# A change to a kernel

A Trainium2 kernel in raw Bass. Each change is traced through the code before it is run; then its result is given, and at the end why.

## The kernel

This version passes the check below. Parts that the changes do not touch are left out, as marked.

~~~python
import numpy as np
import concourse.bass as bass
from concourse import mybir
from contextlib import ExitStack
def preln_attention_ffn(nc: bass.Bass, x_d, wqkv_d, bqkv_d, wout_d, bout_d, relk_d, relv_d, relvc_d, alphas_d,
                        wffn_d, bffn_d, lorab_d, out_d):
    f32, bf16 = mybir.dt.float32, mybir.dt.bfloat16
    ALU, ACT = mybir.AluOpType, mybir.ActivationFunctionType
    AX = mybir.AxisListType
    B, N, DIM = x_d.shape
    P = 128
    VOCAB, DH = relv_d.shape
    MAXREL = (VOCAB - 1) // 2
    NP = wqkv_d.shape[1] // (3 * P)
    ORDER = alphas_d.shape[1] // NP
# ... lines 16 to 18 left out
    E_ = 8
    R_ = lorab_d.shape[0] // E_
    SCALING = 16 / R_
    EPS = 1e-5
    T = N // P
    TILES = B * T
    PAIRS = B * NP
    HEADS = 2 * PAIRS
# ... lines 27 to 29 left out
    WIN = 192
    FILL = MAXREL - 1
    DYN = P + FILL
# ... lines 33 to 39 stand in the diff
    ctx = ExitStack()
    with ctx:
        def sb(name, shape, dt=f32):
            return ctx.enter_context(nc.sbuf_tensor(name, shape, dt))
        def sem(name):
            return ctx.enter_context(nc.semaphore(name))
        ident = sb("ident", [P, P])
        ones = sb("ones", [P, P])
        mask = sb("mask", [P, 2, T, MAXREL])
# ... lines 49 to 51 left out
        relv = sb("relv", [P, T, DH])
        edge = sb("edge", [P, T, DH])
        clipv = sb("clipv", [P, DH])
# ... lines 55 to 62 left out
        bout = sb("bout", [P, DIM])
        wffn = sb("wffn", [P, FFN])
        bffn = sb("bffn", [P, FFN])
# ... lines 66 to 68 left out
        mv = sb("mv", [P, TILES, 2])
        std = sb("std", [P, TILES])
        rstd = sb("rstd", [P, TILES])
# ... lines 72 to 75 left out
        v_sb = [sb(f"v_sb{i}", [P, T, P]) for i in range(2)]
# ... lines 77 to 86 left out
        a_sb = [sb(f"a_sb{i}", [P, T, N]) for i in range(3)]
        aT = [sb(f"aT{i}", [P, 2, T, N]) for i in range(4)]
        clip = [sb(f"clip{i}", [P, 2, T, MAXREL]) for i in range(2)]
        diag = [sb(f"diag{i}", [P, 2, T, P]) for i in range(2)]
        diagT = [sb(f"diagT{i}", [P, 2, T, P]) for i in range(2)]
        r1T = [sb(f"r1T{i}", [P, N]) for i in range(3)]
        r2T = [sb(f"r2T{i}", [P, N]) for i in range(2)]
        r3T = [sb(f"r3T{i}", [P, N]) for i in range(2)]
        rows = [sb(f"rows{i}", [P, 2, T, P]) for i in range(2)]
# ... lines 96 to 101 stand in the diff
        ginv = sb("ginv", [P, TILES])
        gbf = sb("gbf", [P, TILES, E_], bf16)
        z_sb = sb("z_sb", [P, TILES, E_, R_])
        zT = sb("zT", [P, B, P])
        def pb(name):
            return ctx.enter_context(nc.psum_tensor(name, [P, 512], f32))
        ps_qk, ps_p0, ps_p1, ps_s0, ps_s1, ps_a, ps_d, ps_y = (
# ... lines 109 to 118 stand in the diff
        made, scratch_zero = sem("made"), sem("scratch_zero")
        relk_done, cols_done, relv_done = sem("relk_done"), sem("cols_done"), sem("relv_done")
        alpha_exp, alpha_done, wk_done = sem("alpha_exp"), sem("alpha_done"), sem("wk_done")
        dve_p, row_stats, var_done, std_done = sem("dve_p"), sem("row_stats"), sem("var_done"), sem("std_done")
        xn_done, xnT_ready, xnT_saved = sem("xn_done"), sem("xnT_ready"), sem("xnT_saved")
        qk_ready, qk_saved, q0_ready = sem("qk_ready"), sem("qk_saved"), sem("q0_ready")
        p_ready, band_saved, band_filled = sem("p_ready"), sem("band_saved"), sem("band_filled")
        band_out = [sem(f"band_out{i}") for i in range(4)]
        skew_in = [sem(f"skew_in{i}") for i in range(4)]
        s_ready, s_saved, s_added = sem("s_ready"), sem("s_saved"), sem("s_added")
        top_step, nmax_done = sem("top_step"), sem("nmax_done")
        limit_done, ramp_done, pen_added = sem("limit_done"), sem("ramp_done"), sem("pen_added")
        exp_done, rinv_done, normed = sem("exp_done"), sem("rinv_done"), sem("normed")
        diag_out = [sem(f"diag_out{i}") for i in range(DRING)]
        diag_in = [sem(f"diag_in{i}") for i in range(DRING)]
        t_ready, t_saved = sem("t_ready"), sem("t_saved")
        g_ready, g_saved, clipped = sem("g_ready"), sem("g_saved"), sem("clipped")
        v_ready, v_saved = sem("v_ready"), sem("v_saved")
# ... lines 137 to 145 stand in the diff
        by_done, warmed = sem("by_done"), sem("warmed")
        out_sent = sem("out_sent")
        block = ctx.enter_context(nc.Block())
        def on(p):
            return 0 <= p < PAIRS
        def past(p):
            return min(p + 1, PAIRS)
        def reach(eng, semaphore, value):
            if value > 0:
                eng.wait_ge(semaphore, value)
        def ring(eng, semaphores, i):
# ... lines 157 to 163 stand in the diff
        def _(sp):
            for g in range(GROUPS):
                sp.dma_start(x_sb[:, 4 * g:4 * g + 4, :], x_d[2 * g:2 * g + 2].rearrange("b (t p) d -> p (b t) d", p=P)
# ... lines 167 to 169 left out
            sp.dma_start(wqkv[:, 2:NP, :], wqkv_d[:, 2 * 3 * P:].rearrange("p (h c) -> p h c", h=NP - 2)).then_inc(w_in2, 16)
            sp.wait_ge(made, MADE)
# ... lines 172 to 239 left out
        def _(pool):
            nc.gpsimd.memset(ones[:], 1.0).then_inc(made, 1)
            nc.gpsimd.memset(zeros[:], 0.0).then_inc(made, 1)
            pool.wait_ge(made, 2)
            nc.gpsimd.affine_select(out=ident[:], in_=ones[:], compare_op=ALU.is_equal, fill=0.0, base=0,
                                    pattern=[[-1, P]], channel_multiplier=1).then_inc(made, 1)
            for h in range(2):
                nc.gpsimd.affine_select(out=mask[:, h, 0, :], in_=ones[:, 0:MAXREL], compare_op=ALU.is_ge, fill=0.0,
                                        base=-1, pattern=[[1, MAXREL]], channel_multiplier=-1).then_inc(made, 1)
                nc.gpsimd.affine_select(out=mask[:, h, 1, :], in_=ones[:, 0:MAXREL], compare_op=ALU.is_ge, fill=0.0,
                                        base=-1 - MAXREL, pattern=[[-1, MAXREL]], channel_multiplier=1).then_inc(made, 1)
            pool.wait_ge(made, 7)
# ... lines 252 to 257 stand in the diff
                pool.wait_ge(s_saved, g + 1)
                near = bass.AP(s_sb[g % 4][:].tensor, 0, [[T * N, P], [N + MAXREL, T], [1, WIN]])
                nc.gpsimd.tensor_tensor(near, near, skew[p % 2][:, g % 2, :, :], ALU.add).then_inc(s_added, 1)
            def negative_max(g):
                pool.wait_ge(top_step, 14 * g + 2)
                reach(pool, exp_done, T * (g - 1))
                nc.gpsimd.tensor_scalar(nmax[g % 2][:], top8[g % 2][:, :, 0], -1.0, 1.0, ALU.mult,
                                        ALU.mult).then_inc(nmax_done, 1)
            def scale_limit(g):
                pool.wait_ge(top_step, 14 * (g + 1))
                reach(pool, ramp_done, T * (g - 1))
                nc.gpsimd.tensor_scalar(limit[g % 2][:], top8[g % 2][:, :, TOPK - 1], STEEP, 1.0, ALU.mult,
                                        ALU.mult).then_inc(limit_done, 1)
# ... lines 271 to 275 left out
            def add_penalty(g):
                pool.wait_ge(ramp_done, T * (g + 1))
                nc.gpsimd.tensor_tensor(s_sb[g % 4][:], s_sb[g % 4][:], pen[g % 2][:], ALU.subtract).then_inc(pen_added, 1)
            def normalise(g):
                pool.wait_ge(rinv_done, g + 1)
                for t in range(T):
                    nc.gpsimd.tensor_scalar(a_sb[g % 3][:, t, :], a_sb[g % 3][:, t, :], rinv[g % 2][:, t:t + 1], 1.0,
                                            ALU.mult, ALU.mult).then_inc(normed, 1)
            def clip_block(p):
                pool.wait_ge(t_saved, 2 * p + 2)
                reach(pool, r1_ready, 2 * (p - 1))
                src = bass.AP(aT[p % 4][:].tensor, MAXREL, [[2 * T * N, P], [T * N, 2], [N + MAXREL, T], [1, MAXREL]])
                nc.gpsimd.tensor_tensor(clip[p % 2][:], src, mask[:], ALU.mult).then_inc(clipped, 1)
            def scale_wout(hp, a, e):
                pool.wait_ge(alpha_done, 1)
                pool.wait_ge(wout_in, 16 * 2)
# ... lines 292 to 297 stand in the diff
                if on(q - 2):
                    clip_block(q - 2)
                if on(q):
# ... lines 301 to 308 left out
                    normalise(2 * q - 1)
                if on(q):
                    scale_limit(2 * q)
# ... lines 312 to 317 stand in the diff
                    add_skew(2 * q + 2)
                if 1 <= q <= NP:
# ... lines 320 to 331 stand in the diff
            scale_limit(2 * q - 1)
            clip_block(q - 2)
            negative_max(2 * q)
            add_penalty(2 * q - 1)
            add_skew(2 * q + 1)
# ... lines 337 to 348 stand in the diff
                                        (bqkv[:], bqkv_d.rearrange("p (h c) -> p h c", h=NP), cols_in)):
                act.dma_start(dst, src).then_inc(semaphore, 16)
            act.wait_ge(var_done, 1)
            nc.scalar.activation(std[:, 0:4], mv[:, 0:4, 1], ACT.Sqrt).then_inc(std_done, 1)
            def save_xnT(g):
                act.wait_ge(xnT_ready, g + 1)
                nc.scalar.copy(xnT[:, g * 4 * P:(g + 1) * 4 * P], ps_y[:]).then_inc(xnT_saved, 1)
            def save_aT(g):
# ... lines 357 to 359 left out
                nc.scalar.copy(aT[p % 4][:, g % 2, :, :].rearrange("p c n -> p (c n)"), ps_a[:]).then_inc(t_saved, 1)
# ... lines 361 to 375 left out
            def save_queries(p):
                hp = p % NP
# ... lines 378 to 389 left out
            def save_band(p):
                for h in range(2):
                    ring(act, band_out, 2 * p + h - 4)
                    act.wait_ge(p_ready, 2 * p + h + 1)
                    nc.scalar.copy(band[p % 2][:, h, FILL:FILL + 2 * P], ps_p[h][:, 0:2 * P]).then_inc(band_saved, 1)
            def save_scores(p):
                for h in range(2):
                    act.wait_ge(s_ready, 2 * p + h + 1)
                    reach(act, exp_done, T * (2 * p + h - 3))
                    nc.scalar.copy(s_sb[(2 * p + h) % 4][:].rearrange("p t n -> p (t n)"), ps_s[h][:]).then_inc(s_saved, 1)
            def save_diagonals(p):
                act.wait_ge(g_ready, p + 1)
                reach(act, r1_ready, 2 * (p - 1))
                nc.scalar.copy(diagT[p % 2][:].rearrange("p h t n -> p (h t n)"), ps_d[:]).then_inc(g_saved, 1)
            def save_values(p):
# ... lines 405 to 416 stand in the diff
                reach(act, proj_done, p - 1)
                nc.scalar.copy(r2T[p % 2][:], ps_r2[:, 0:N]).then_inc(r2_saved, 1)
            def save_third(p):
                act.wait_ge(r3_ready, 2 * p + 2)
                reach(act, proj_done, p - 1)
                nc.scalar.copy(r3T[p % 2][:], ps_r3[:, 0:N]).then_inc(r3_saved, 1)
            def save_rows(q):
                i = q - 2
                a, e = (0 if on(q - 2) else 1), (2 if on(q - 3) else 1)
                act.wait_ge(rows_ready, i + 1)
                reach(act, r2_ready, 2 * (i - 1))
# ... lines 428 to 433 stand in the diff
                if on(q + 3):
                    save_queries(q + 3)
# ... lines 436 to 440 left out
                if on(q - 2):
                    save_diagonals(q - 2)
# ... lines 443 to 446 left out
                if on(q - 3):
                    save_second(q - 3)
# ... lines 449 to 455 stand in the diff
                    save_aT(2 * q - 1)
# ... lines 457 to 467 stand in the diff
            def save_zT(i, a, e):
                act.wait_ge(zT_ready, i + 1)
# ... lines 470 to 475 left out
            nc.scalar.activation(std[:, 4:TILES], mv[:, 4:TILES, 1], ACT.Sqrt).then_inc(std_done, 1)
# ... lines 477 to 483 left out
            act.wait_ge(relv_done, 2 * T + 1)
            for q in range(0, PAIRS):
# ... lines 486 to 526 stand in the diff
        def _(dve):
            steps = [0]
            def own(ins):
                steps[0] += 1
                ins.then_inc(dve_p, 1)
                dve.wait_ge(dve_p, steps[0])
            def moments(a, e):
                for i in range(a, e):
                    if i % 4 == 0:
                        dve.wait_ge(x_in[i // 4], 16)
                    nc.vector.bn_stats(stats[:, i, :], x_sb[:, i, :]).then_inc(row_stats, 1)
                for i in range(a, e):
                    dve.wait_ge(row_stats, a + i + 1)
# ... lines 540 to 595 left out
            def row_moments(b):
                n = 2 * TILES + 2 * T * b
                dve.wait_ge(y_done, b + 1)
                for t in range(T):
                    nc.vector.bn_stats(stats[:, T * b + t, :], y_sb[:, T * b + t, :]).then_inc(row_stats, 1)
                for t in range(T):
                    dve.wait_ge(row_stats, n + t + 1)
                    nc.vector.bn_aggr(mv[:, T * b + t, :], stats[:, T * b + t, :]).then_inc(row_stats, 1)
            def mask_last(g):
                dve.wait_ge(top_step, STEPS * (g + 1))
                dve.wait_ge(pen_added, g - 1)
                for t in range(T):
                    own(nc.vector.tensor_scalar(pen[g % 2][:, t, :], s_sb[g % 4][:, t, :], top8[g % 2][:, t, TOPK - 1:TOPK],
                                                PENALTY, ALU.is_lt, ALU.mult))
                nc.vector.tensor_tensor(s_sb[g % 4][:], s_sb[g % 4][:], pen[g % 2][:], ALU.subtract).then_inc(pen_added, 1)
            def normalise_last(g):
                dve.wait_ge(rinv_done, g + 1)
# ... lines 613 to 644 stand in the diff
                    dve.wait_ge(l_ready, T * i + t + 1)
                    nc.vector.tensor_tensor(o_sb[:, T * a + t:T * e:T, :],
                                            ps_l[T * i + t][:, 0:(e - a) * DIM].rearrange("p (i d) -> p i d", d=DIM),
                                            y_sb[:, T * a + t:T * e:T, :], ALU.add).then_inc(o_done, 1)
            for g in range(HEADS):
                top(g)
                if g == 0:
                    dve.wait_ge(alpha_exp, 1)
# ... lines 653 to 685 stand in the diff
            mm, transpose = nc.tensor.matmul, nc.tensor.transpose
            def normal_columns(g):
                pe.wait_ge(xn_done, 4 * (g + 1))
                reach(pe, xnT_saved, g)
                for i in range(4):
                    last = transpose(ps_y[:, i * P:(i + 1) * P], xn[:, 4 * g + i, :], ident[:])
                last.then_inc(xnT_ready, 1)
            def attention_columns(g):
                pe.wait_ge(normed, T * (g + 1))
                reach(pe, t_saved, g)
                for c in range(T):
                    for t in range(T):
                        last = transpose(ps_a[:, c * N + t * P:c * N + (t + 1) * P],
                                         a_sb[g % 3][:, t, c * P:(c + 1) * P], ident[:])
                last.then_inc(t_ready, 1)
            def queries_and_keys(p):
                b, hp = divmod(p, NP)
# ... lines 703 to 715 left out
            def values(p):
                b, hp = divmod(p, NP)
                pe.wait_ge(qk_saved, 2 * past(p + 4))
                reach(pe, v_saved, p)
                for c in range(T):
                    last = mm(ps_v[:, c * P:(c + 1) * P], xnT[:, b * N + c * P:b * N + (c + 1) * P],
                              wqkv[:, hp, 2 * P:3 * P], start=True, stop=True)
                last.then_inc(v_ready, 1)
            def relative_keys(p):
# ... lines 725 to 729 left out
                for t in range(T):
                    for h in range(2):
                        d = slice(h * DH, (h + 1) * DH)
                        last = mm(ps_p[h][:, t * P:(t + 1) * P], q_sb[p % 3][d, t * P:(t + 1) * P], relkt[d, t, :],
                                  start=True, stop=True)
                        if t == T - 1:
                            last.then_inc(p_ready, 1)
            def scores(p):
                pe.wait_ge(qk_saved, 2 * p + 2)
                reach(pe, s_saved, 2 * p)
                for t in range(T):
                    for h in range(2):
                        d = slice(h * DH, (h + 1) * DH)
                        last = mm(ps_s[h][:, t * N:(t + 1) * N], q_sb[p % 3][d, t * P:(t + 1) * P], k_sb[p % 3][d, :],
                                  start=True, stop=True)
                        if t == T - 1:
                            last.then_inc(s_ready, 1)
# ... lines 747 to 774 stand in the diff
                        d = slice(h * DH, (h + 1) * DH)
# ... lines 776 to 804 stand in the diff
            def powers_back(q):
                pe.wait_ge(r1_saved, 2 * past(q - 2))
                reach(pe, r2_saved, q - 2)
                for i, r in ((0, r1T[(q - 2) % 3]), (1, r2T[(q - 3) % 2])):
                    if on(q - 2 - i):
                        for t in range(T):
# ... lines 811 to 817 stand in the diff
                    relative_keys(q + 2)
                if on(q + 1):
# ... lines 820 to 822 left out
                if on(q - 2):
                    diagonal_columns(q - 2)
                if on(q - 3):
                    second_power(q - 3)
                if on(q - 4):
                    third_power(q - 4)
                if on(q - 2):
                    first_power(q - 2)
                if on(q - 1):
                    attention_columns(2 * q - 1)
                    values(q - 1)
                if on(q - 4):
# ... lines 835 to 855 stand in the diff
                last.then_inc(zT_ready, 1)
            def experts(i, a, e):
                pe.wait_ge(zT_saved, i + 1)
                for b in range(a, e):
                    for t in range(T):
                        z = slice(t * E_ * R_, (t + 1) * E_ * R_)
                        last = mm(ps_l[T * i + t][:, (b - a) * DIM:(b - a + 1) * DIM], zT[z, b, :], lorab[z, :],
                                  start=True, stop=True)
                        if b == e - 1:
                            last.then_inc(l_ready, 1)
            pe.wait_ge(made, MADE)
# ... lines 867 to 874 left out
            for q in range(0, PAIRS):
                slot(q)
# ... lines 877 to 921 stand in the diff
           L0_attn_rel_v_emb, L0_attn_alphas_raw, L0_ffn_base_w, L0_ffn_base_b, L0_ffn_lora_A, L0_ffn_lora_B,
           L0_ffn_router_w, L0_ffn_router_b):
    import concourse.bacc as bacc
    from concourse.bass_utils import run_bass_kernel_spmd
    f = {k: np.asarray(v) for k, v in dict(
        x=L0_attn_x, wqkv=L0_attn_Wqkv, bqkv=L0_attn_bqkv, wout=L0_attn_Wout, bout=L0_attn_bout,
        relk=L0_attn_rel_k_emb, relv=L0_attn_rel_v_emb, alphas=L0_attn_alphas_raw, bw=L0_ffn_base_w,
# ... lines 929 to 932 left out
    relv = f["relv"][::-1]
# ... lines 934 to 957 left out
~~~

## The check

Each version is built for the chip and then run in the instruction-level simulator with its race detector on. The run must end, and the outputs must be finite and agree with the reference within bounds. A version can fail by a data race, a semaphore race, a deadlock, NaN or inf, wrong values, a read of memory that it has not written, or a refusal by the build. The simulator fills memory that was never written with NaN and refuses most reads of bytes that still belong to an earlier tile.

## Change 1, to the kernel above

~~~diff
--- before.py
+++ after.py
@@ -33,7 +33,8 @@
     ROW = 2 * DYN + P
     LEFT = MAXREL
     AROW = 2 * WIN + 2 * MAXREL
-    FFN = DIM + E_ + R_
+    REST = E_ + R_
+    FFN = DIM + REST
     DRING = 4
     band_d = [nc.dram_tensor(f"band_scratch{i}", (P, 2 * ROW), f32).ap() for i in range(2)]
     diag_d = [nc.dram_tensor(f"diag_scratch{i}", (P, AROW), f32).ap() for i in range(DRING)]
@@ -96,6 +97,9 @@
         y_sb, yn, ynT, o_sb = x_sb, xn, xnT, xn
         ffn = sb("ffn", [P, TILES, FFN])
         warm = sb("warm", [P, 1])
+        halves = sb("halves", [P, T])
+        eps = sb("eps", [P, 1])
+        shift = sb("shift", [P, TILES])
         lmax = sb("lmax", [P, TILES])
         gate = sb("gate", [P, TILES, E_])
         gsum = sb("gsum", [P, TILES])
@@ -109,10 +113,8 @@
             pb(n) for n in ("ps_qk", "ps_p0", "ps_p1", "ps_s0", "ps_s1", "ps_a", "ps_d", "ps_y"))
         ps_p, ps_s = [ps_p0, ps_p1], [ps_s0, ps_s1]
         ps_v, ps_r1, ps_r2, ps_r3, ps_rows = ps_qk, ps_d, ps_p1, ps_p0, ps_d
-        ps_x = [ps_s0, ps_s1, ps_s0, ps_s1, ps_y]
-        ps_f = [ps_s0, ps_s1, ps_s0, ps_s1, ps_s0, ps_s1, ps_s0, ps_p0]
         ps_z = [ps_qk, ps_a, ps_d]
-        ps_l = [ps_s0, ps_s1, ps_qk, ps_a, ps_p0, ps_p1]
+        ps_l = [ps_s0, ps_s1, ps_qk, ps_a, ps_y, ps_p1]
         x_in = [sem(f"x_in{g}") for g in range(TILES // 4)]
         relk_in, cols_in, w_in, w_in2, late_in, wout_in, ffn_in = (
             sem(n) for n in ("relk_in", "cols_in", "w_in", "w_in2", "late_in", "wout_in", "ffn_in"))
@@ -137,9 +139,12 @@
         r1_ready, r2_ready, r3_ready = sem("r1_ready"), sem("r2_ready"), sem("r3_ready")
         r1_saved, r2_saved, r3_saved = sem("r1_saved"), sem("r2_saved"), sem("r3_saved")
         rows_ready, rows_saved = sem("rows_ready"), sem("rows_saved")
-        proj_done, y_done, y_stats = sem("proj_done"), sem("y_done"), sem("y_stats")
-        std2_done, yn_done, ynT_ready, ynT_saved = sem("std2_done"), sem("yn_done"), sem("ynT_ready"), sem("ynT_saved")
-        f_ready, f_saved = sem("f_ready"), sem("f_saved")
+        proj_done, y_done, var2_done = sem("proj_done"), sem("y_done"), sem("var2_done")
+        rstd2_done, shift_done, yn_done = sem("rstd2_done"), sem("shift_done"), sem("yn_done")
+        ynT_ready, ynT_saved, layer_ready, layer_saved = (
+            sem(n) for n in ("ynT_ready", "ynT_saved", "layer_ready", "layer_saved"))
+        last_root, last_yn, last_ynT, last_f = sem("last_root"), sem("last_yn"), sem("last_ynT"), sem("last_f")
+        f_ready, f_saved, last_f_saved = sem("f_ready"), sem("f_saved"), sem("last_f_saved")
         lmax_done, gate_exp = sem("lmax_done"), sem("gate_exp")
         z_done, zT_ready, zT_saved = sem("z_done"), sem("zT_ready"), sem("zT_saved")
         l_ready, o_done = sem("l_ready"), sem("o_done")
@@ -157,7 +162,8 @@
             if i >= 0:
                 eng.wait_ge(semaphores[i % len(semaphores)], 16 * (i // len(semaphores) + 1))
         SLOTS = range(-3, PAIRS + 4)
-        MADE = 1 + 1 + 1 + 4 + 1 + 1 + 1
+        MADE = 1 + 1 + 1 + 4 + 1 + 1 + 1 + 1 + 1
+        INSIDE = B - 2
         DONE = TILES - T
         GROUPS = TILES // 4
         @block.sync
@@ -252,6 +258,8 @@
             nc.gpsimd.tensor_scalar(mask[:, :, 1, :], mask[:, :, 1, :], -1.0, 1.0, ALU.mult, ALU.mult).then_inc(made, 1)
             nc.gpsimd.memset(bffn[:, DIM + E_:FFN], 0.0).then_inc(made, 1)
             nc.gpsimd.memset(warm[:], 1.0).then_inc(made, 1)
+            nc.gpsimd.memset(halves[:], -0.5).then_inc(made, 1)
+            nc.gpsimd.memset(eps[:], EPS).then_inc(made, 1)
             def add_skew(g):
                 p = g // 2
                 ring(pool, skew_in, g)
@@ -292,6 +300,31 @@
                 for i in range(a, e):
                     nc.gpsimd.tensor_scalar(wk[:, i, hp, :], wout[:, hp, :], al[:, hp, i:i + 1], 1.0, ALU.mult,
                                             ALU.mult).then_inc(wk_done, 1)
+            def second_variance(b):
+                i = slice(T * b, T * (b + 1))
+                pool.wait_ge(row_stats, 2 * TILES + 2 * T * (b + 1))
+                nc.gpsimd.tensor_scalar(rstd[:, i], mv[:, i, 1], EPS, 1.0, ALU.add, ALU.mult).then_inc(var2_done, 1)
+                nc.gpsimd.tensor_scalar(shift[:, i], mv[:, i, 0], -1.0, 1.0, ALU.mult, ALU.mult).then_inc(var2_done, 1)
+            def second_scale(b):
+                i = slice(T * b, T * (b + 1))
+                pool.wait_ge(var2_done, 2 * (b + 1))
+                nc.gpsimd.tensor_tensor(rstd[:, i], rstd[:, i], halves[:], ALU.pow).then_inc(rstd2_done, 1)
+            def second_normal(b):
+                i = slice(T * b, T * (b + 1))
+                pool.wait_ge(rstd2_done, b + 1)
+                nc.gpsimd.tensor_tensor(shift[:, i], shift[:, i], rstd[:, i], ALU.mult).then_inc(shift_done, 1)
+                pool.wait_ge(shift_done, b + 1)
+                for i in range(T * b, T * (b + 1)):
+                    nc.gpsimd.tensor_scalar(yn[:, i, :], y_sb[:, i, :], rstd[:, i:i + 1], shift[:, i:i + 1], ALU.mult,
+                                            ALU.add).then_inc(yn_done, 1)
+            def second_steps(q):
+                b = q // NP - 1
+                if b >= 0 and q % NP == 5:
+                    second_variance(b)
+                if b >= 0 and q % NP == 6:
+                    second_scale(b)
+                if b >= 0 and q % NP == 7:
+                    second_normal(b)
             def slot(q):
                 if on(q - 1):
                     scale_limit(2 * q - 1)
@@ -312,6 +345,7 @@
                     negative_max(2 * q + 1)
                 if 1 <= q <= NP:
                     scale_wout(q - 1, 0, 2)
+                second_steps(q)
                 if on(q):
                     add_penalty(2 * q)
                 if on(q + 1):
@@ -320,12 +354,9 @@
                     scale_wout(q - 1, 2, ORDER)
                 if on(q):
                     normalise(2 * q)
-            def add_base(i, a, e):
-                pool.wait_ge(f_saved, e // T)
-                if i == 2:
-                    pool.wait_ge(z_done, 1)
-                pool.wait_ge(y_done, e // T)
+            def add_base(a, e):
                 nc.gpsimd.tensor_tensor(y_sb[:, a:e, :], y_sb[:, a:e, :], ffn[:, a:e, 0:DIM], ALU.add).then_inc(by_done, 1)
+            pool.wait_ge(made, MADE)
             for q in range(-3, PAIRS - 1):
                 slot(q)
             q = PAIRS - 1
@@ -337,12 +368,17 @@
             normalise(2 * q - 1)
             scale_limit(2 * q)
             negative_max(2 * q + 1)
+            second_steps(q)
             add_penalty(2 * q)
             normalise(2 * q)
             clip_block(q - 1)
             clip_block(q)
-            for i, (a, e) in enumerate(((0, 4), (4, 8), (8, DONE), (DONE, TILES))):
-                add_base(i, a, e)
+            pool.wait_ge(normed, T * HEADS)
+            for i, (a, e) in enumerate(((0, T * INSIDE // 2), (T * INSIDE // 2, T * INSIDE), (T * INSIDE, DONE))):
+                pool.wait_ge(f_saved, i + 1)
+                add_base(a, e)
+            pool.wait_ge(last_f_saved, 1)
+            add_base(DONE, TILES)
         @block.scalar
         def _(act):
             for dst, src, semaphore in ((relk[0:DH, :], relk_d, relk_in), (relk[DH:P, :], relk_d, relk_in),
@@ -405,12 +441,12 @@
                 act.wait_ge(v_ready, p + 1)
                 reach(act, r1_ready, 2 * (p - 1))
                 nc.scalar.copy(v_sb[p % 2][:].rearrange("p t d -> p (t d)"), ps_v[:, 0:N]).then_inc(v_saved, 1)
-            def save_first(p):
+            def save_first(p, r1):
                 hp = p % NP
                 act.wait_ge(r1_ready, 2 * p + 2)
                 reach(act, proj_done, p - 2)
                 for t in range(T):
-                    nc.scalar.activation(r1T[p % 3][:, t * P:(t + 1) * P], ps_r1[:, t * P:(t + 1) * P], ACT.Identity,
+                    nc.scalar.activation(r1T[p % 3][:, t * P:(t + 1) * P], r1[:, t * P:(t + 1) * P], ACT.Identity,
                                          bias=rcol[:, hp, t:t + 1], scale=1.0).then_inc(r1_saved, 1)
             def save_second(p):
                 act.wait_ge(r2_ready, 2 * p + 2)
@@ -428,6 +464,22 @@
                 reach(act, r3_ready, 2 * (i - 2))
                 nc.scalar.copy(rows[i % 2][:, a:e, :, :].rearrange("p r t d -> p (r t d)"),
                                ps_rows[:, a * N:e * N]).then_inc(rows_saved, 1)
+            def save_rows_of(r, i, count):
+                act.wait_ge(rows_ready, count)
+                nc.scalar.copy(rows[i][:, r, :, :].rearrange("p t d -> p (t d)"), ps_rows[:, r * N:(r + 1) * N]
+                               ).then_inc(rows_saved, 1)
+            def save_ynT(b):
+                act.wait_ge(ynT_ready, b + 1)
+                nc.scalar.copy(ynT[:, T * b * P:T * (b + 1) * P], ps_p0[:, N:2 * N]).then_inc(ynT_saved, 1)
+            def save_layer(b, t):
+                act.wait_ge(layer_ready, T * b + t + 1)
+                nc.scalar.copy(ffn[:, T * b + t, :], ps_p1[:, N:N + FFN]).then_inc(layer_saved, 1)
+            def second_steps(q):
+                b = q // NP - 2
+                if 0 <= b < INSIDE and q % NP == 0:
+                    save_ynT(b)
+                if 0 <= b < INSIDE and q % NP in (1, 2):
+                    save_layer(b, q % NP - 1)
             def slot(q):
                 if on(q - 1):
                     ramp(2 * q - 1)
@@ -449,7 +501,8 @@
                 if on(q - 4):
                     save_third(q - 4)
                 if on(q - 2):
-                    save_first(q - 2)
+                    save_first(q - 2, ps_r1)
+                second_steps(q)
                 if on(q):
                     exponent(2 * q)
                 if on(q - 1):
@@ -457,11 +510,6 @@
                     save_values(q - 1)
                 if on(q - 2):
                     save_rows(q)
-            def root(a, e):
-                nc.scalar.activation(std[:, a:e], mv[:, a:e, 1], ACT.Sqrt).then_inc(std2_done, 1)
-            def save_ynT(g, a, e):
-                act.wait_ge(ynT_ready, g + 1)
-                nc.scalar.copy(ynT[:, a * P:e * P], ps_x[g][:, 0:(e - a) * P]).then_inc(ynT_saved, 1)
             def gate_weights(i, a, e):
                 act.wait_ge(lmax_done, i + 1)
                 nc.scalar.activation(gate[:, a:e, :], gate[:, a:e, :], ACT.Exp).then_inc(gate_exp, 1)
@@ -486,41 +534,41 @@
                 slot(q)
                 if 0 <= q < GROUPS - 1:
                     save_xnT(q + 1)
-                if q == PAIRS - 2:
-                    act.wait_ge(y_stats, 1)
-                    root(0, DONE)
+            save_values(PAIRS - 1)
+            save_ynT(INSIDE)
             q = PAIRS
+            save_diagonals(q - 2)
             save_aT(2 * q - 2)
             exponent(2 * q - 1)
-            save_diagonals(q - 2)
             save_second(q - 3)
             save_third(q - 4)
-            save_values(q - 1)
+            save_first(q - 2, ps_r1)
+            save_rows(q)
             save_aT(2 * q - 1)
-            save_first(q - 2)
-            save_ynT(0, 0, 4)
-            save_ynT(1, 4, 8)
-            save_rows(q)
-            save_diagonals(q - 1)
             save_second(q - 2)
-            save_first(q - 1)
-            save_ynT(2, 8, 12)
-            save_ynT(3, 12, DONE)
-            save_third(q - 3)
-            save_rows(q + 1)
-            save_second(q - 1)
-            save_third(q - 2)
-            save_rows(q + 2)
-            save_third(q - 1)
             gate_weights(0, 0, DONE)
             nc.scalar.activation(warm[:, 0:1], warm[:, 0:1], ACT.Sqrt).then_inc(warmed, 1)
+            save_third(q - 3)
+            act.wait_ge(r3_ready, 2 * (q - 3))
+            save_rows_of(1, (q - 1) % 2, q)
+            save_third(q - 2)
+            save_diagonals(q - 1)
+            save_first(q - 1, ps_s1)
+            act.wait_ge(r2_ready, 2 * (q - 2))
+            save_rows_of(0, (q - 1) % 2, q + 1)
             save_zT(0, 0, 4)
+            save_second(q - 1)
+            act.wait_ge(r3_ready, 2 * (q - 2))
+            save_rows_of(1, q % 2, q + 2)
             save_zT(1, 4, B - 1)
-            act.wait_ge(y_stats, 2)
-            root(DONE, TILES)
+            save_third(q - 1)
+            act.wait_ge(row_stats, 4 * TILES)
+            nc.scalar.activation(std[:, DONE:TILES], mv[:, DONE:TILES, 1], ACT.Sqrt, bias=eps[:, 0:1]).then_inc(last_root, 1)
             act.wait_ge(warmed, 1)
             nc.scalar.activation(warm[:, 0:1], warm[:, 0:1], ACT.Exp).then_inc(warmed, 1)
-            save_ynT(4, DONE, TILES)
+            act.wait_ge(last_f, 2 * T)
+            nc.scalar.copy(ffn[:, DONE:TILES, 0:DIM], ps_p0[:, 0:T * DIM].rearrange("p (t c) -> p t c", t=T)
+                           ).then_inc(last_f_saved, 1)
             gate_weights(1, DONE, TILES)
             save_zT(2, B - 1, B)
         @block.vector
@@ -613,32 +661,28 @@
                 for t in range(T):
                     nc.vector.tensor_scalar(a_sb[g % 3][:, t, :], a_sb[g % 3][:, t, :], rinv[g % 2][:, t:t + 1], None,
                                             ALU.mult).then_inc(normed, 1)
-            def second_normal(a, e):
-                for i in range(a, e):
-                    nc.vector.tensor_scalar(yn[:, i, :], y_sb[:, i, :], mv[:, i, 0:1], rstd[:, i:i + 1],
-                                            ALU.subtract, ALU.mult).then_inc(yn_done, 1)
-            def ready_variance(a, e):
-                dve.wait_ge(row_stats, 2 * TILES + 2 * e)
-                nc.vector.tensor_scalar(mv[:, a:e, 1], mv[:, a:e, 1], EPS, None, ALU.add).then_inc(y_stats, 1)
-            def add_layer_bias(b):
-                dve.wait_ge(f_ready, b + 1)
-                nc.vector.tensor_tensor(ffn[:, T * b:T * (b + 1), :],
-                                        ps_f[b][:, 0:T * FFN].rearrange("p (t c) -> p t c", t=T),
+            def add_bias(a, e):
+                dve.wait_ge(layer_saved, e)
+                nc.vector.tensor_tensor(ffn[:, a:e, 0:DIM + E_], ffn[:, a:e, 0:DIM + E_],
+                                        bffn[:, 0:DIM + E_].unsqueeze(1).to_broadcast([P, e - a, DIM + E_]), ALU.add
+                                        ).then_inc(f_saved, 1)
+            def add_layer_bias(a, e):
+                dve.wait_ge(f_ready, 1)
+                nc.vector.tensor_tensor(ffn[:, a:e, :], ps_s0[:, 0:T * FFN].rearrange("p (t c) -> p t c", t=T),
                                         bffn[:].unsqueeze(1).to_broadcast([P, T, FFN]), ALU.add).then_inc(f_saved, 1)
-            def low_rank(i, a, e):
+            def gate_logits(a, e, logits):
+                own(nc.vector.tensor_reduce(lmax[:, a:e], logits, AX.X, ALU.max))
+                nc.vector.tensor_tensor(gate[:, a:e, :], logits, lmax[:, a:e].unsqueeze(2).to_broadcast([P, e - a, E_]),
+                                        ALU.subtract).then_inc(lmax_done, 1)
+            def low_rank(i, a, e, middle):
                 n = e - a
-                dve.wait_ge(f_saved, e // T)
-                own(nc.vector.tensor_reduce(lmax[:, a:e], ffn[:, a:e, DIM:DIM + E_], AX.X, ALU.max))
-                nc.vector.tensor_tensor(gate[:, a:e, :], ffn[:, a:e, DIM:DIM + E_],
-                                        lmax[:, a:e].unsqueeze(2).to_broadcast([P, n, E_]), ALU.subtract).then_inc(lmax_done, 1)
                 dve.wait_ge(gate_exp, i + 1)
                 own(nc.vector.tensor_reduce(gsum[:, a:e], gate[:, a:e, :], AX.X, ALU.add))
                 own(nc.vector.reciprocal(ginv[:, a:e], gsum[:, a:e]))
                 own(nc.vector.tensor_tensor(gbf[:, a:e, :], gate[:, a:e, :],
                                             ginv[:, a:e].unsqueeze(2).to_broadcast([P, n, E_]), ALU.mult))
                 nc.vector.tensor_tensor(z_sb[:, a:e, :, :], gbf[:, a:e, :].unsqueeze(3).to_broadcast([P, n, E_, R_]),
-                                        ffn[:, a:e, DIM + E_:FFN].unsqueeze(2).to_broadcast([P, n, E_, R_]),
-                                        ALU.mult).then_inc(z_done, 1)
+                                        middle.unsqueeze(2).to_broadcast([P, n, E_, R_]), ALU.mult).then_inc(z_done, 1)
             def send_rows(i, a, e):
                 dve.wait_ge(by_done, (2, 3, 4)[i])
                 for t in range(T):
@@ -653,33 +697,34 @@
                     own(nc.vector.tensor_scalar(al[:], al[:], 1.0, None, ALU.add))
                     nc.vector.reciprocal(al[:], al[:]).then_inc(alpha_done, 1)
                 q = g // 2
-                if g == 2 * (PAIRS - 3):
-                    ready_variance(0, DONE)
                 if g % 2 == 0 and q >= NP + 4 and q % NP == 4:
                     add_projection(q // NP - 1)
                     row_moments(q // NP - 1)
             mask_last(HEADS - 1)
-            dve.wait_ge(std2_done, 1)
-            own(nc.vector.reciprocal(rstd[:, 0:DONE], std[:, 0:DONE]))
-            second_normal(0, 4)
+            dve.wait_ge(ffn_in, 64)
+            add_bias(0, T * INSIDE // 2)
             divide(HEADS - 1)
             normalise_last(HEADS - 1)
-            second_normal(4, DONE)
-            dve.wait_ge(ffn_in, 64)
-            for b in range(B - 1):
-                add_layer_bias(b)
-            low_rank(0, 0, DONE)
+            add_bias(T * INSIDE // 2, T * INSIDE)
+            add_layer_bias(T * INSIDE, DONE)
+            dve.wait_ge(f_saved, 3)
+            gate_logits(0, DONE, ffn[:, 0:DONE, DIM:DIM + E_])
+            low_rank(0, 0, DONE, ffn[:, 0:DONE, DIM + E_:FFN])
             add_projection(B - 1)
             row_moments(B - 1)
-            dve.wait_ge(row_stats, 4 * TILES)
-            nc.vector.tensor_scalar(mv[:, DONE:TILES, 1], mv[:, DONE:TILES, 1], EPS, None, ALU.add).then_inc(y_stats, 1)
+            dve.wait_ge(last_root, 1)
+            own(nc.vector.reciprocal(rstd[:, DONE:TILES], std[:, DONE:TILES]))
+            for i in range(DONE, TILES):
+                nc.vector.tensor_scalar(yn[:, i, :], y_sb[:, i, :], mv[:, i, 0:1], rstd[:, i:i + 1],
+                                        ALU.subtract, ALU.mult).then_inc(last_yn, 1)
+            dve.wait_ge(ynT_ready, B)
+            nc.vector.tensor_copy(ynT[:, DONE * P:TILES * P], ps_y[:, 0:T * P]).then_inc(last_ynT, 1)
             send_rows(0, 0, 4)
-            dve.wait_ge(std2_done, 2)
-            own(nc.vector.reciprocal(rstd[:, DONE:TILES], std[:, DONE:TILES]))
-            second_normal(DONE, TILES)
+            dve.wait_ge(last_f, T)
+            last = ps_p1[:, 0:T * REST].rearrange("p (t c) -> p t c", t=T)
+            gate_logits(DONE, TILES, last[:, :, 0:E_])
             send_rows(1, 4, B - 1)
-            add_layer_bias(B - 1)
-            low_rank(1, DONE, TILES)
+            low_rank(1, DONE, TILES, last[:, :, E_:REST])
             send_rows(2, B - 1, B)
         @block.tensor
         def _(pe):
@@ -747,28 +792,33 @@
             def diagonal_columns(p):
                 for g in (2 * p, 2 * p + 1):
                     ring(pe, diag_in, g)
-                reach(pe, rows_saved, p)
+                reach(pe, rows_saved, p if p < PAIRS - 1 else p + 1)
                 for h in range(2):
                     for t in range(T):
                         last = transpose(ps_d[:, (h * T + t) * P:(h * T + t + 1) * P], diag[p % 2][:, h, t, :], ident[:])
                 last.then_inc(g_ready, 1)
-            def first_power(p):
+            def value_part(p, r1):
                 pe.wait_ge(v_saved, p + 1)
                 pe.wait_ge(t_saved, 2 * p + 2)
-                pe.wait_ge(g_saved, p + 1)
-                pe.wait_ge(clipped, p + 1)
                 for c in range(T):
                     for h in range(2):
                         d = slice(h * DH, (h + 1) * DH)
-                        mm(ps_r1[d, 0:N], v_sb[p % 2][:, c, d], aT[p % 4][:, h, c, :], start=(c == 0), stop=False)
+                        mm(r1[d, 0:N], v_sb[p % 2][:, c, d], aT[p % 4][:, h, c, :], start=(c == 0), stop=False)
+            def relative_part(p, r1):
+                pe.wait_ge(g_saved, p + 1)
+                pe.wait_ge(clipped, p + 1)
                 for t in range(T):
                     for h in range(2):
                         d = slice(h * DH, (h + 1) * DH)
-                        mm(ps_r1[d, t * P:(t + 1) * P], relv[:, t, :], diagT[p % 2][:, h, t, :], start=False, stop=False)
+                        mm(r1[d, t * P:(t + 1) * P], relv[:, t, :], diagT[p % 2][:, h, t, :], start=False, stop=False)
                 for h in range(2):
                     d = slice(h * DH, (h + 1) * DH)
-                    mm(ps_r1[d, MAXREL:MAXREL + P], clipv[:], clip[p % 2][:, h, :, :].rearrange("p t n -> p (t n)"),
+                    mm(r1[d, MAXREL:MAXREL + P], clipv[:], clip[p % 2][:, h, :, :].rearrange("p t n -> p (t n)"),
                        start=False, stop=True).then_inc(r1_ready, 1)
+            def first_power(p):
+                pe.wait_ge(g_saved, p + 1)
+                value_part(p, ps_r1)
+                relative_part(p, ps_r1)
             def next_power(ps, r, i, p, ready):
                 for c in range(T):
                     for h in range(2):
@@ -776,29 +826,33 @@
                         last = mm(ps[d, 0:N], r[:, i, c, d], aT[p % 4][:, h, c, :], start=(c == 0), stop=(c == T - 1))
                         if c == T - 1:
                             last.then_inc(ready, 1)
-            def project(p):
+            def project(p, parts=range(ORDER)):
                 b, hp = divmod(p, NP)
                 pe.wait_ge(wk_done, ORDER * min(p + 1, NP))
-                pe.wait_ge(r1_saved, 2 * p + 2)
-                pe.wait_ge(r2_saved, p + 1)
-                if hp == 0:
-                    reach(pe, y_done, b)
-                    for t in range(T):
-                        mm(ps_y[:, t * DIM:(t + 1) * DIM], ident[:], bout[:], start=(t == 0), stop=False)
-                for i, r in enumerate((r1T[p % 3], r2T[p % 2], r3T[p % 2])):
-                    if i == 2:
+                for i in parts:
+                    r = (r1T[p % 3], r2T[p % 2], r3T[p % 2])[i]
+                    if i == 0:
+                        pe.wait_ge(r1_saved, 2 * p + 2)
+                        if hp == 0:
+                            reach(pe, y_done, b)
+                            for t in range(T):
+                                mm(ps_y[:, t * DIM:(t + 1) * DIM], ident[:], bout[:], start=(t == 0), stop=False)
+                    elif i == 1:
+                        pe.wait_ge(r2_saved, p + 1)
+                    else:
                         pe.wait_ge(r3_saved, p + 1)
                     for t in range(T):
                         last = mm(ps_y[:, t * DIM:(t + 1) * DIM], r[:, t * P:(t + 1) * P], wk[:, i, hp, :],
                                   start=False, stop=(hp == NP - 1 and i == ORDER - 1 and t == T - 1))
-                last.then_inc(proj_done, 1)
+                    if i == ORDER - 1:
+                        last.then_inc(proj_done, 1)
             def second_power(p):
-                pe.wait_ge(rows_saved, p + 1)
+                pe.wait_ge(rows_saved, p + 1 if p < PAIRS - 1 else p + 2)
                 pe.wait_ge(band_saved, 2 * past(p + 5))
                 reach(pe, r2_saved, p)
                 next_power(ps_r2, rows[p % 2], 0, p, r2_ready)
             def third_power(p):
-                pe.wait_ge(rows_saved, p + 2)
+                pe.wait_ge(rows_saved, p + 2 if p < PAIRS - 1 else p + 3)
                 pe.wait_ge(band_saved, 2 * past(p + 6))
                 reach(pe, r3_saved, p)
                 next_power(ps_r3, rows[(p + 1) % 2], 1, p, r3_ready)
@@ -811,7 +865,30 @@
                             last = transpose(ps_rows[:, (i * T + t) * P:(i * T + t + 1) * P], r[:, t * P:(t + 1) * P],
                                              ident[:])
                 last.then_inc(rows_ready, 1)
+            def power_back(r, source):
+                for t in range(T):
+                    last = transpose(ps_rows[:, (r * T + t) * P:(r * T + t + 1) * P], source[:, t * P:(t + 1) * P], ident[:])
+                last.then_inc(rows_ready, 1)
+            def second_columns(b):
+                pe.wait_ge(yn_done, T * (b + 1))
+                reach(pe, ynT_saved, b)
+                for t in range(T):
+                    last = transpose(ps_p0[:, N + t * P:N + (t + 1) * P], yn[:, T * b + t, :], ident[:])
+                last.then_inc(ynT_ready, 1)
+            def layer(b, t):
+                pe.wait_ge(ffn_in, 64)
+                pe.wait_ge(ynT_saved, b + 1)
+                reach(pe, layer_saved, T * b + t)
+                i = T * b + t
+                mm(ps_p1[:, N:N + FFN], ynT[:, i * P:(i + 1) * P], wffn[:], start=True, stop=True).then_inc(layer_ready, 1)
+            def second_steps(q):
+                b = q // NP - 2
+                if 0 <= b < INSIDE and q % NP == 0:
+                    second_columns(b)
+                if 0 <= b < INSIDE and q % NP in (1, 2):
+                    layer(b, q % NP - 1)
             def slot(q):
+                second_steps(q)
                 if on(q + 3):
                     queries_and_keys(q + 3)
                 if on(q + 2):
@@ -835,21 +912,9 @@
                     project(q - 4)
                 if on(q - 2):
                     powers_back(q)
-            def second_columns(g, a, e):
-                pe.wait_ge(yn_done, e)
-                reach(pe, ynT_saved, g - 1)
-                for i in range(a, e):
-                    last = transpose(ps_x[g][:, (i - a) * P:(i - a + 1) * P], yn[:, i, :], ident[:])
-                last.then_inc(ynT_ready, 1)
-            def layer(b):
-                pe.wait_ge(ynT_saved, 4 if b < B - 1 else 5)
-                reach(pe, f_saved, b - 1)
-                for t in range(T):
-                    i = b * T + t
-                    last = mm(ps_f[b][:, t * FFN:(t + 1) * FFN], ynT[:, i * P:(i + 1) * P], wffn[:], start=True, stop=True)
-                last.then_inc(f_ready, 1)
             def middle_columns(i, a, e):
                 pe.wait_ge(z_done, 1 if e < B else 2)
+                pe.wait_ge((v_saved, t_saved, rows_saved)[i], (PAIRS, HEADS, PAIRS + 2)[i])
                 for b in range(a, e):
                     last = transpose(ps_z[i][:, (b - a) * P:(b - a + 1) * P],
                                      z_sb[:, T * b:T * (b + 1), :, :].rearrange("p t e r -> p (t e r)"), ident[:])
@@ -877,45 +942,67 @@
                 if 0 <= q < GROUPS - 1:
                     normal_columns(q + 1)
             q = PAIRS
-            pe.wait_ge(ffn_in, 64)
+            values(q - 1)
+            second_columns(INSIDE)
+            diagonal_columns(q - 2)
             attention_columns(2 * q - 2)
-            diagonal_columns(q - 2)
             second_power(q - 3)
+            pe.wait_ge(ynT_saved, INSIDE + 1)
+            for t in range(T):
+                i = T * INSIDE + t
+                last = mm(ps_s0[:, t * FFN:(t + 1) * FFN], ynT[:, i * P:(i + 1) * P], wffn[:], start=True, stop=True)
+            last.then_inc(f_ready, 1)
             third_power(q - 4)
-            values(q - 1)
+            first_power(q - 2)
+            project(q - 4)
+            powers_back(q)
             attention_columns(2 * q - 1)
-            first_power(q - 2)
-            second_columns(0, 0, 4)
-            second_columns(1, 4, 8)
-            powers_back(q)
-            project(q - 4)
+            second_power(q - 2)
+            third_power(q - 3)
+            pe.wait_ge(s_saved, HEADS)
+            value_part(q - 1, ps_s1)
+            pe.wait_ge(rows_saved, q - 1)
+            pe.wait_ge(r2_saved, q - 1)
+            power_back(1, r2T[(q - 2) % 2])
+            project(q - 3)
+            third_power(q - 2)
             diagonal_columns(q - 1)
-            second_power(q - 2)
-            first_power(q - 1)
-            second_columns(2, 8, 12)
-            second_columns(3, 12, DONE)
-            third_power(q - 3)
-            layer(0)
-            powers_back(q + 1)
-            project(q - 3)
-            layer(1)
+            project(q - 2, (0, 1))
+            relative_part(q - 1, ps_s1)
+            project(q - 2, (2,))
+            pe.wait_ge(r1_saved, 2 * q)
+            power_back(0, r1T[(q - 1) % 3])
+            middle_columns(0, 0, 4)
             second_power(q - 1)
-            third_power(q - 2)
-            layer(2)
-            powers_back(q + 2)
-            layer(3)
-            layer(4)
+            middle_columns(1, 4, B - 1)
+            pe.wait_ge(r2_saved, q)
+            power_back(1, r2T[(q - 1) % 2])
+            project(q - 1, (0,))
             third_power(q - 1)
-            layer(5)
-            layer(6)
-            project(q - 2)
-            project(q - 1)
-            middle_columns(0, 0, 4)
-            middle_columns(1, 4, B - 1)
+            project(q - 1, (1, 2))
+            pe.wait_ge(f_saved, 3)
             experts(0, 0, 4)
             experts(1, 4, B - 1)
-            second_columns(4, DONE, TILES)
-            layer(B - 1)
+            pe.wait_ge(r3_saved, q)
+            pe.wait_ge(r2_saved, q)
+            for t in range(T):
+                mm(ps_p1[:, t * REST:(t + 1) * REST], ident[:], bffn[:, DIM:FFN], start=(t == 0), stop=False)
+            for t in range(T):
+                mm(ps_p0[:, t * DIM:(t + 1) * DIM], ident[:], bffn[:, 0:DIM], start=(t == 0), stop=False)
+            pe.wait_ge(last_yn, T)
+            pe.wait_ge(y_done, B)
+            for t in range(T):
+                last = transpose(ps_y[:, t * P:(t + 1) * P], yn[:, DONE + t, :], ident[:])
+            last.then_inc(ynT_ready, 1)
+            pe.wait_ge(last_ynT, 1)
+            for t in range(T):
+                i = DONE + t
+                mm(ps_p1[:, t * REST:(t + 1) * REST], ynT[:, i * P:(i + 1) * P], wffn[:, DIM:FFN], start=False,
+                   stop=(t == T - 1)).then_inc(last_f, 1)
+            for t in range(T):
+                i = DONE + t
+                mm(ps_p0[:, t * DIM:(t + 1) * DIM], ynT[:, i * P:(i + 1) * P], wffn[:, 0:DIM], start=False,
+                   stop=(t == T - 1)).then_inc(last_f, 1)
             middle_columns(2, B - 1, B)
             experts(2, B - 1, B)
 def kernel(L0_attn_x, L0_attn_Wqkv, L0_attn_bqkv, L0_attn_Wout, L0_attn_bout, L0_attn_rel_k_emb,
~~~

### Trace

1. Hunks in order.
- `REST`; SBUF `halves`, `eps`, `shift`; `ps_x`, `ps_f` removed; `ps_l[4]` becomes `ps_y`.
- New semaphores `var2_done`, `rstd2_done`, `shift_done`, `layer_*`, `last_*`; `MADE` 10 to 12; `INSIDE`.
- Pool: two memsets; `second_variance/scale/normal` (with `ALU.pow`); `add_base` waits moved out; `wait_ge(made, MADE)`.
- Act: `save_first(p, r1)`, `save_rows_of`, `save_ynT` from `ps_p0[:, N:2N]`, `save_layer` from `ps_p1[:, N:]`; tail reordered.
- Vector: `add_bias`, `add_layer_bias` from `ps_s0`, `gate_logits`; new tail.
- PE: `first_power` split, `project(parts)`, new `rows_saved` counts, `second_columns`, `layer`, new tail, extra wait in `middle_columns`.

2. Sizes. `T*N` fills a 512-column bank and `2*T*P` does too, so T=2, N=256. `ps_f` had 8 entries, so B=8, TILES=16, DONE=14, INSIDE=6. `t*E_*R_` spans 128 partitions, so R_=8, REST=16. DH=64. NP is not printed; `q % NP == 7` needs NP≥8. With NP=8, PAIRS=64 and HEADS=128. DIM=128 gives FFN=144, and `N:N+FFN` = 256:400 fits the bank.

3. `made`. There are 7 increments before `wait_ge(made, 7)`, then mask, bffn, warm, halves, eps: 12 = MADE. Pool waits for 12 before reading `halves`. Act reads `eps` long after PE passed its own `made` wait. Counts agree.

4. Pool second norm. Vector `row_moments(b)` runs at q=8(b+1)+4 and brings `row_stats` to 32+4(b+1), the value `second_variance(b)` waits for at q=8(b+1)+5. Batches 0..6 are covered; b=6 normalises at q=63 through the tail `second_steps(q)`. `var2_done` 2(b+1), `rstd2_done` and `shift_done` chain each read-after-write. `yn_done` ends at 14, and `second_columns(6)` waits for 14. Whether GpSimd `tensor_tensor` takes `ALU.pow`, the Trainium skill does not say; this stays an open build risk. `rstd[:, i]` and `yn` = `xn` overwrite first-norm data consumed in the first slots, far upstream through `row_stats`.

5. `ps_p0` in the loop, b=0, q=16. PE writes `ps_p0[:, 256:512]` first in slot 16.
- Earlier Act readers of that bank are `save_band(17)` and `save_third(11)` in Act slot 15. PE's `project(11)` in slot 15 waits `r3_saved ≥ 12`, and `third_power(11)` waited `band_saved ≥ 36`. Both reads are done.
- After the transposes PE issues `relative_keys(18)` and `third_power(12)` into columns 0:256 of the same bank.
- Act's `save_ynT(0)` sits after `save_first(14)`. That call waits `r1_ready ≥ 30`, which follows `third_power(12)` on PE, where matmuls complete in order. So the copy comes after these writes.
- The next PE write is `relative_keys(19)` in slot 17. Before it, `layer(0,0)` waits `ynT_saved ≥ 1`. The bank is closed.

6. `ps_p1`, q=17. `layer(0,0)` writes 256:400. The prior reader `save_second(13)` is ordered by `powers_back(16)` reaching `r2_saved ≥ 14`. `save_layer(0,0)` follows `save_first(15)`, so it comes after `second_power(14)`. Slot 18 `layer(0,1)` reaches `layer_saved ≥ 1`.
Does `save_layer(0,1)` precede slot 19's `relative_keys(21)` into `ps_p1`? No `layer_saved` wait exists there. However, `powers_back(18)` is last in PE slot 18, and `values(17)`/`attention_columns` only wait on earlier Act work. `relative_keys`' own waits (725–729) are left out. The printed `queries_and_keys` waits are also left out. Act's `save_queries(q+3)` of slot 19 follows `save_layer` in Act order, but `relative_keys(21)` needs the queries of pair 21, saved in Act slot 18 before `save_layer`. The printed PE waits in slot 18 reach at most `r1_saved ≥ 34` (`save_first(16)`), the instruction just before `save_layer(0,1)`.

7. Continuing step 6: is anything after `save_first(16)` awaited before `relative_keys(21)`? In Act slot 18, after `second_steps` come `exponent(36)`, `save_aT(35)`, `save_values(17)`, `save_rows(18)`. PE's `queries_and_keys(22)` in slot 19 overwrites `ps_qk`, which is `ps_v`, read by `save_values(17)`. It therefore has to wait on `v_saved ≥ 18` in the left-out lines 703–715, and the alias `ps_v = ps_qk` makes that wait necessary. `save_values(17)` completes after `save_layer` on the FIFO Act queue. The suspicion is probably closed, on unprinted lines.

8. Tail `rows_saved`. `save_rows(q)` for q=2..64 gives 63; three `save_rows_of` give 64, 65, 66. `rows_ready` matches: 63 from `powers_back`, then 64, 65, 66 against counts q, q+1, q+2.
- `second_power(62)` waits 63. `third_power(62)` waits 64 for `rows[1][:,1]`.
- `diagonal_columns(63)` waits 64. `second_power(63)` waits 65, `third_power(63)` 66.
- `power_back(1, r2T[0])` waits 63 and `r2_saved ≥ 63`. `power_back(0)` follows `relative_part(63)`, which waited `g_saved ≥ 64`.
- The last `power_back(1)` follows `second_power(63)`.

9. Tail order for cycles. Act `save_values(63)`, `save_ynT(6)`, diagonals, aT, second(61), third(60), first(62), rows and aT(127) pair with the PE order. What slot 63 already holds in left-out lines is unchanged. `gate_weights(0)` needs vector `add_layer_bias`, whose `f_ready` comes early. Act `save_third(61)` stands behind it, and vector's prerequisites (`divide`, `normalise_last(127)`) do not need it. `save_zT(0)` needs `middle_columns(0)`, issued after `power_back(0)`. `send_rows(0)` needs `by_done` 2, and pool needs `f_saved` and `normed`. `send_rows(1)` needs `experts(1)`, already issued. No cycle.

10. Tail banks.
- `ps_s0` matmul for `f_ready`: its earlier reader is `save_scores(63)` in Act slot 62, covered by `ynT_saved ≥ 7`. `experts(0)` waits `f_saved ≥ 3`.
- `ps_s1`: `value_part` waits `s_saved`; `experts(0)` overwrites it after `r1_saved ≥ 128`.
- `second_columns(6)` into `ps_p0`: `project(59)` waited `save_third(59)`.
- `experts(1)` writes `ps_qk` and `ps_a`, which hold `ps_z[0]` and `ps_z[1]`. It waits `zT_saved ≥ 2`.
- `project(61)` overwrites nothing unread. `save_third(62)` reaches `proj_done ≥ 61`.

11. Last batch. `experts(2)` writes `ps_l[4]` = `ps_y` and `ps_l[5]` = `ps_p1`. `ps_y` was copied (`last_ynT`). `ps_p1` is read by `low_rank(1)`, and `z_done` 2 precedes `middle_columns(2)`.
Does the `ps_p1` read collide with a write? `gate_logits` waits `last_f ≥ 2`; the later matmuls go to `ps_p0`, another bank. Its `tensor_tensor` has one PSUM input. The bias seeds use `start` only at t=0 with disjoint columns, which the Trainium skill, PSUM — Partial Sum Buffer, gives as a working idiom.

12. Removed waits of `add_base`. Old call 2 waited `z_done`; `add_base` only reads `ffn[..., 0:DIM]` and updates `y_sb`, read earlier by pool's own `second_normal`. `yn_done` reaches pool through PE, Act and `f_saved` (`layer_saved`, or `ynT_saved` then `f_ready`). For the last rows, `last_f_saved` follows `last_yn`. `gate_logits(0)` has vector wait `f_saved ≥ 3`. `zT`, `o_sb` = `yn` are written after `l_ready`, downstream of the transposes.

13. Weighing. No certain fault shows in the printed lines. The riskiest access is `save_layer(b,1)` on `ps_p1` against `relative_keys`, closed only through the `ps_qk`/`v_saved` ordering in left-out lines. Next is `ALU.pow` on GpSimd at build. A pass is expected, with a race as the likeliest alternative.

Verdict before the run: it passes the check (chance of passing: 57 in 100).

### Result

The version passed the check. It also gave the right result on a Trainium2 chip.

## Why change 1 passed

A near version failed with a data race:

~~~text
PsumBankConflict: PSUM bank conflict (core 0): Activation READ(ps_p0) and the earlier DVE READ(ps_p0) both use PSUM bank 1, partitions 0-31, and nothing orders them: the earlier instruction is DVE instruction #2043 and engine Activation is only synchronized with DVE instructions through #2040.
Prior Instruction I-12228 : DVE TensorReduce wait:S[last_f]>=2 out=[dt.float32@lmax_set+14:[[16, 128], [1, 2]]] in=[dt.float32@ps_p0_set+128:[[512, 128], [144, 2], [1, 8]]] op=AluOpType.max axis=AxisListType.X  update:S[dve_p]++1
[cut]
~~~

From that version to this one (the hunks that bear on the fault; one other is left out):

~~~diff
--- before.py
+++ after.py
@@ -566,6 +567,7 @@
             act.wait_ge(warmed, 1)
             nc.scalar.activation(warm[:, 0:1], warm[:, 0:1], ACT.Exp).then_inc(warmed, 1)
-            act.wait_ge(last_f, T)
-            nc.scalar.copy(ffn[:, DONE:TILES, :].rearrange("p t c -> p (t c)"), ps_p0[:, 0:T * FFN]).then_inc(last_f_saved, 1)
+            act.wait_ge(last_f, 2 * T)
+            nc.scalar.copy(ffn[:, DONE:TILES, 0:DIM], ps_p0[:, 0:T * DIM].rearrange("p (t c) -> p t c", t=T)
+                           ).then_inc(last_f_saved, 1)
             gate_weights(1, DONE, TILES)
             save_zT(2, B - 1, B)
@@ -720,8 +722,8 @@
             send_rows(0, 0, 4)
             dve.wait_ge(last_f, T)
-            last = ps_p0[:, 0:T * FFN].rearrange("p (t c) -> p t c", t=T)
-            gate_logits(DONE, TILES, last[:, :, DIM:DIM + E_])
+            last = ps_p1[:, 0:T * REST].rearrange("p (t c) -> p t c", t=T)
+            gate_logits(DONE, TILES, last[:, :, 0:E_])
             send_rows(1, 4, B - 1)
-            low_rank(1, DONE, TILES, last[:, :, DIM + E_:FFN])
+            low_rank(1, DONE, TILES, last[:, :, E_:REST])
             send_rows(2, B - 1, B)
         @block.tensor
@@ -983,6 +985,9 @@
             experts(1, 4, B - 1)
             pe.wait_ge(r3_saved, q)
+            pe.wait_ge(r2_saved, q)
             for t in range(T):
-                mm(ps_p0[:, t * FFN:(t + 1) * FFN], ident[:], bffn[:], start=(t == 0), stop=False)
+                mm(ps_p1[:, t * REST:(t + 1) * REST], ident[:], bffn[:, DIM:FFN], start=(t == 0), stop=False)
+            for t in range(T):
+                mm(ps_p0[:, t * DIM:(t + 1) * DIM], ident[:], bffn[:, 0:DIM], start=(t == 0), stop=False)
             pe.wait_ge(last_yn, T)
             pe.wait_ge(y_done, B)
@@ -993,5 +998,9 @@
             for t in range(T):
                 i = DONE + t
-                mm(ps_p0[:, t * FFN:(t + 1) * FFN], ynT[:, i * P:(i + 1) * P], wffn[:], start=False,
+                mm(ps_p1[:, t * REST:(t + 1) * REST], ynT[:, i * P:(i + 1) * P], wffn[:, DIM:FFN], start=False,
+                   stop=(t == T - 1)).then_inc(last_f, 1)
+            for t in range(T):
+                i = DONE + t
+                mm(ps_p0[:, t * DIM:(t + 1) * DIM], ynT[:, i * P:(i + 1) * P], wffn[:, 0:DIM], start=False,
                    stop=(t == T - 1)).then_inc(last_f, 1)
             middle_columns(2, B - 1, B)
~~~

The weakest place is the last batch's layer output, which two engines read from PSUM after `last_f`. The rule comes from the Trainium skill, PSUM — Partial Sum Buffer: two engines must not touch one bank and quadrant at once, reads against reads included, even at different columns. The message agrees.

In the near version both readers used `ps_p0`. The prior instruction, I-12228, is the `tensor_reduce` of `gate_logits(DONE, TILES, last[:, :, DIM:DIM + E_])`: offset 128, step 144, 8 columns, waiting on `last_f` ≥ 2. The Activation read is likely `nc.scalar.copy(ffn[:, DONE:TILES, :]..., ps_p0[:, 0:T * FFN])` after `act.wait_ge(last_f, T)`. Both waited on the same count and neither on the other.

This version splits the result by reader. The router and low-rank columns go to `ps_p1[:, t * REST:(t + 1) * REST]`, read only by VectorE. The base columns go to `ps_p0[:, t * DIM:(t + 1) * DIM]`, read only by ScalarE. `last_f` reaches 2 after the `ps_p1` matmuls and 4 after the `ps_p0` ones, so `dve.wait_ge(last_f, T)` and `act.wait_ge(last_f, 2 * T)` each cover their own bank. The added `pe.wait_ge(r2_saved, q)` names ScalarE's last read of `ps_r2`, an alias of `ps_p1`, before the seed. Whether it is needed was not run: the same wait already stands before `power_back(1, r2T[(q - 1) % 2])`.

The trace in hindsight. Step 11 came nearest: "the later matmuls go to `ps_p0`, another bank". It tested VectorE against TensorE, not against ScalarE's copy, the pair that failed nearby.

Step 3's "Counts agree" and step 1's "`MADE` 10 to 12" are both right.
Step 10's "`project(59)` waited `save_third(59)`" holds as cover for `second_columns(6)`: `project(59)` stands in slot 63, before the tail.
Step 12 is false in one point: `zT` is not written after `l_ready`. `save_zT` writes it after `zT_ready`, and `experts` waits for `zT_saved` before it gives `l_ready`. No fault follows, since `zT` is a buffer of its own; for `o_sb` = `yn` the sentence holds.

Steps 6, 7 and 9 rested on left-out lines (`relative_keys`, `queries_and_keys`, slot contents); step 2 guessed NP=8. The pass settles `ALU.pow` on GpSimd at build and shows no race on `save_layer` against `relative_keys`.

To carry over. When a change lets two engines read one matmul result straight from PSUM, list the readers per bank: ScalarE and VectorE reads of one bank and quadrant need a wait between them or separate banks, even at disjoint columns.
